# A change to a kernel

A Trainium2 kernel in Tile for eight cores. Each change is traced through the code before it is run; then its result is given, and at the end why.

## The inputs

From the reference program:

~~~python
kernel_name = 'mk_sandwich_d1_jaxref_r8_e8132b'
~~~

The reference program's inputs, by name, type and shape, before any split over the cores:

~~~text
L0_attn_hidden_states: bfloat16 [2, 512, 512]
L0_attn_in_proj_w: bfloat16 [18560, 512]
L0_attn_conv_w: bfloat16 [10240, 1, 4]
L0_attn_conv_b: bfloat16 [10240]
L0_attn_dt_bias: bfloat16 [128]
L0_attn_A_log: bfloat16 [128]
L0_attn_D: bfloat16 [128]
L0_attn_norm_w: bfloat16 [8192]
L0_attn_out_proj_w: bfloat16 [512, 8192]
L0_ffn_base_W: bfloat16 [512, 512]
L0_ffn_gate_W: bfloat16 [28, 512]
L0_ffn_lora_A: bfloat16 [28, 8, 512]
L0_ffn_lora_B: bfloat16 [28, 512, 8]
~~~

## The kernel

This version passes the check below.

~~~python
import concourse.bass as bass
import concourse.tile as tile
from concourse import mybir
ALL = ("core_a", "core_b", "hbm")
BF = mybir.dt.bfloat16
F32 = mybir.dt.float32
U32 = mybir.dt.uint32
AF = mybir.ActivationFunctionType
OP = mybir.AluOpType
GROUPS = [list(range(8))]
def input_shard_spec():
    return {
        "L0_attn_dt_bias": (ALL,),
        "L0_attn_A_log": (ALL,),
        "L0_attn_D": (ALL,),
        "L0_attn_norm_w": (ALL,),
        "L0_attn_out_proj_w": (None, ALL),
    }
def kernel(tc: tile.TileContext, ins: dict, outs: list) -> None:
    nc = tc.nc
    out = outs[0]
    x_in = ins["L0_attn_hidden_states"]
    W = ins["L0_attn_in_proj_w"]
    conv_w = ins["L0_attn_conv_w"]
    conv_b = ins["L0_attn_conv_b"]
    V, S, G, T, Y = nc.vector, nc.scalar, nc.gpsimd, nc.tensor, nc.sync
    EPS = 1e-5
    PE_CONV = {7, 8, 9}
    ET = mybir.EngineType
    RS512 = 512.0 ** -0.5
    with (
        tc.sbuf_pool(name="const", bufs=1) as cp,
        tc.sbuf_pool(name="work", bufs=2) as wp,
        tc.sbuf_pool(name="w1", bufs=1) as w1,
        tc.sbuf_pool(name="w3", bufs=3) as w3,
        tc.psum_pool(name="psA", bufs=8) as psA,
        tc.manual_schedule(engines={ET.PE, ET.Activation, ET.DVE, ET.Pool}),
    ):
        pid = Y.partition_id()
        xt = [cp.tile([128, 4, 512], BF, name=f"xt{b}") for b in range(2)]
        def load_x(b, t0, n):
            S.dma_start(
                out=xt[b][:, t0 : t0 + n, :],
                in_=x_in[b, 128 * t0 : 128 * (t0 + n), :].rearrange("(t p) f -> p t f", p=128),
            )
        alog_bf = cp.tile([128, 16], BF, name="alog_bf")
        dtb_bf = cp.tile([128, 16], BF, name="dtb_bf")
        load_x(0, 0, 2)
        load_x(0, 2, 2)
        S.dma_start(out=alog_bf[:], in_=ins["L0_attn_A_log"][:].partition_broadcast(128))
        load_x(1, 0, 2)
        load_x(1, 2, 2)
        S.dma_start(out=dtb_bf[:], in_=ins["L0_attn_dt_bias"][:].partition_broadcast(128))
        WTdt = cp.tile([128, 4, 16], BF, name="WTdt")
        WTbc = cp.tile([128, 4, 256], BF, name="WTbc")
        WTx = cp.tile([128, 4, 1024], BF, name="WTx")
        WTg = cp.tile([128, 4, 1024], BF, name="WTg")
        def load_wg(q):
            Y.dma_start_transpose(
                out=WTg[:, :, 256 * q : 256 * q + 256],
                in_=W[bass.ds(pid * 1024 + 256 * q, 256), :],
            )
        load_wg(0)
        load_wg(1)
        load_wg(2)
        load_wg(3)
        Y.dma_start_transpose(out=WTbc[:, :, 0:128], in_=W[bass.ds(pid * 128 + 16384, 128), :])
        Y.dma_start_transpose(out=WTbc[:, :, 128:256], in_=W[bass.ds(pid * 128 + 17408, 128), :])
        Y.dma_start_transpose(out=WTdt[:], in_=W[bass.ds(pid * 16 + 18432, 16), :])
        cw_bf = cp.tile([128, 10, 4], BF, name="cw_bf")
        cb_bf = cp.tile([128, 10], BF, name="cb_bf")
        Y.dma_start(out=cw_bf[:, 8, :], in_=conv_w[bass.ds(pid * 128 + 8192, 128), 0, :])
        Y.dma_start(out=cw_bf[:, 9, :], in_=conv_w[bass.ds(pid * 128 + 9216, 128), 0, :])
        Y.dma_start(
            out=cw_bf[:, 0:8, :],
            in_=conv_w[bass.ds(pid * 1024, 1024), 0, :].rearrange("(c p) k -> p c k", p=128),
        )
        with nc.allow_non_contiguous_dma(reason="small per-channel vectors"):
            Y.dma_start(out=cb_bf[:, 8:9], in_=conv_b[bass.ds(pid * 128 + 8192, 128)].unsqueeze(1))
            Y.dma_start(out=cb_bf[:, 9:10], in_=conv_b[bass.ds(pid * 128 + 9216, 128)].unsqueeze(1))
            Y.dma_start(
                out=cb_bf[:, 0:8],
                in_=conv_b[bass.ds(pid * 1024, 1024)].rearrange("(c p) -> p c", p=128),
            )
        for q in range(4):
            Y.dma_start_transpose(
                out=WTx[:, :, 256 * q : 256 * q + 256],
                in_=W[bass.ds(pid * 1024 + (8192 + 256 * q), 256), :],
            )
        ones = cp.tile([128, 128], BF, name="ones")
        ident = cp.tile([128, 128], BF, name="ident")
        Um = cp.tile([128, 128], BF, name="Um")
        SL = cp.tile([128, 128], BF, name="SL")
        V.memset(ones[:], 1.0)
        mhalf = cp.tile([128, 4], F32, name="mhalf")
        V.memset(mhalf[:], -0.5)
        one_c = cp.tile([128, 1], F32, name="one_c")
        V.memset(one_c[:], 1.0)
        G.affine_select(out=ident[:], in_=ones[:], pattern=[[1, 128]], base=0, channel_multiplier=-1,
                        compare_op=OP.is_equal, fill=0.0)
        def rpow(dst, ms_ap, eps):
            p, n = dst.shape[0], dst.shape[1]
            tmp = wp.tile([128, 4], F32, name="rs_tmp", tag="rs_tmp")
            G.tensor_scalar(out=tmp[:p, 0:n], in0=ms_ap, scalar1=eps, scalar2=None, op0=OP.add)
            G.tensor_tensor(out=dst, in0=tmp[:p, 0:n], in1=mhalf[:p, 0:n], op=OP.pow)
        xT = [cp.tile([128, 4, 512], BF, name=f"xT{b}") for b in range(2)]
        ln_mv, ln_rs = {}, {}
        def ln_stats(b, g):
            mv = cp.tile([128, 2, 2], F32, name=f"ln_mv{b}{g}")
            rs = cp.tile([128, 2], F32, name=f"ln_rs{b}{g}")
            for u in range(2):
                st = wp.tile([128, 6], F32, name="ln_st", tag="ln_st")
                V.bn_stats(out=st[:], in_=xt[b][:, 2 * g + u, :])
                V.bn_aggr(out=mv[:, u, :], in_=st[:])
            rpow(rs[:], mv[:, :, 1], EPS)
            ln_mv[b, g], ln_rs[b, g] = mv, rs
        def ln_apply(b, t, dve_evac=False):
            mv, rs, u = ln_mv[b, t // 2], ln_rs[b, t // 2], t % 2
            xh = wp.tile([128, 512], BF, name="xh", tag="xh")
            V.tensor_scalar(out=xh[:], in0=xt[b][:, t, :], scalar1=mv[:, u, 0:1], scalar2=rs[:, u : u + 1],
                            op0=OP.subtract, op1=OP.mult)
            ps = psA.tile([128, 4, 128], BF, name="ps_xT", tag="A")
            for k in range(4):
                T.transpose(ps[:, k, :], xh[:, 128 * k : 128 * k + 128], ident[:])
            if dve_evac:
                V.tensor_copy(out=xT[b][:, :, 128 * t : 128 * t + 128], in_=ps[:])
            else:
                S.activation(xT[b][:, :, 128 * t : 128 * t + 128], ps[:], AF.Copy)
        cw = cp.tile([128, 10, 4], F32, name="cw")
        cb = cp.tile([128, 10], F32, name="cb")
        dtb = cp.tile([128, 16], F32, name="dtb")
        negA = cp.tile([128, 16], F32, name="negA")
        D_f = cp.tile([128, 8], F32, name="D_f")
        nw = cp.tile([128, 8], F32, name="nw")
        D_bf = cp.tile([128, 8], BF, name="D_bf")
        nw_bf = cp.tile([128, 8], BF, name="nw_bf")
        diag = {}
        for ct in sorted(PE_CONV):
            diag[ct] = cp.tile([128, 4, 128], BF, name=f"diag{ct}")
        def make_diag(ct):
            G.affine_select(out=diag[ct][:], in_=cw[:, ct, :].unsqueeze(2).to_broadcast([128, 4, 128]),
                            pattern=[[0, 4], [1, 128]], base=0, channel_multiplier=-1, compare_op=OP.is_equal, fill=0.0)
        z = w1.tile([128, 8, 16], F32, name="dt_z")
        nz = w1.tile([128, 8, 16], F32, name="dt_nz")
        dtl = w1.tile([128, 8, 16], F32, name="dt_l")
        dt = cp.tile([128, 8, 16], F32, name="dt")
        dtA = cp.tile([128, 8, 16], BF, name="dtA")
        ea = cp.tile([128, 3, 8, 16], F32, name="ea")
        wd = cp.tile([128, 8, 16], F32, name="wd")
        def dt_mm():
            ps = psA.tile([128, 8, 16], F32, name="ps_dt", tag="A")
            for b in range(2):
                for t in range(4):
                    for k in range(4):
                        T.matmul(ps[:, 4 * b + t, :], lhsT=xT[b][:, k, 128 * t : 128 * t + 128], rhs=WTdt[:, k, :],
                                 start=(k == 0), stop=(k == 3))
            V.tensor_tensor(out=z[:], in0=ps[:], in1=dtb[:].unsqueeze(1).to_broadcast([128, 8, 16]), op=OP.add)
            V.scalar_tensor_tensor(out=nz[:], in0=z[:], scalar=-1.0, in1=z[:], op0=OP.mult, op1=OP.min)
        def dt_softplus():
            S.activation(nz[:], nz[:], AF.Exp)
            S.activation(dtl[:], nz[:], AF.Ln, bias=one_c[:])
        def dt_decay():
            V.scalar_tensor_tensor(out=dt[:], in0=z[:], scalar=0.0, in1=dtl[:], op0=OP.max, op1=OP.add)
            V.tensor_tensor(out=dtA[:], in0=dt[:], in1=negA[:].unsqueeze(1).to_broadcast([128, 8, 16]), op=OP.mult)
        def dt_cs():
            ps2 = psA.tile([128, 3, 128], F32, name="ps_cs", tag="A")
            for i, m in enumerate((Um, ones, SL)):
                T.matmul(ps2[:, i, :], lhsT=m[:], rhs=dtA[:].rearrange("p a b -> p (a b)"), start=True, stop=True)
            S.activation(ea[:].rearrange("p a b c -> p a (b c)"), ps2[:], AF.Exp)
            V.tensor_tensor(out=wd[:], in0=ea[:, 2, :, :], in1=dt[:], op=OP.mult)
        xcm = [cp.tile([128, 10, 512], BF, name=f"xcm{b}") for b in range(2)]
        xtok = [cp.tile([128, 4, 1024], BF, name=f"xtok{b}") for b in range(2)]
        btok = [cp.tile([128, 4, 128], BF, name=f"btok{b}") for b in range(2)]
        NX = 3
        xraw = [cp.tile([128, 4 + 512], BF, name=f"xraw{i}") for i in range(NX)]
        for i in range(NX):
            V.memset(xraw[i][:, 0:4], 0.0)
        cnt = [0]
        pend = []
        def flush(n=0):
            while len(pend) > n:
                pend.pop(0)()
        def x_done(b, ct):
            if ct < 8:
                Y.dma_start_transpose(out=xtok[b][:, :, 128 * ct : 128 * ct + 128], in_=xcm[b][:, ct, :])
            elif ct == 8:
                Y.dma_start_transpose(out=btok[b][:], in_=xcm[b][:, 8, :])
        def proj_ct(b, ct, dve_first=False, dve_evac=False):
            ps = psA.tile([128, 512], F32, name="ps_x", tag="A")
            for k in range(4):
                w = WTx[:, k, 128 * ct : 128 * ct + 128] if ct < 8 else WTbc[:, k, 128 * (ct - 8) : 128 * (ct - 7)]
                T.matmul(ps[:], lhsT=w, rhs=xT[b][:, k, :], start=(k == 0), stop=(k == 3))
            if ct in PE_CONV:
                xr = xraw[cnt[0] % NX]
                cnt[0] += 1
                if dve_evac:
                    V.tensor_copy(out=xr[:, 4:], in_=ps[:])
                else:
                    S.activation(xr[:, 4:], ps[:], AF.Copy)
                def second():
                    ps2 = psA.tile([128, 512], F32, name="ps_c", tag="A")
                    for k in range(4):
                        T.matmul(ps2[:], lhsT=diag[ct][:, k, :], rhs=xr[:, 1 + k : 513 + k], start=(k == 0),
                                 stop=(k == 3))
                    S.activation(xcm[b][:, ct, :], ps2[:], AF.Silu, bias=cb[:, ct : ct + 1])
                    x_done(b, ct)
            else:
                acc = w3.tile([128, 512], F32, name="cacc", tag="cacc")
                if dve_first:
                    V.tensor_scalar(out=acc[:], in0=ps[:], scalar1=cw[:, ct, 3:4], scalar2=cb[:, ct : ct + 1],
                                    op0=OP.mult, op1=OP.add)
                else:
                    S.activation(acc[:], ps[:], AF.Identity, bias=cb[:, ct : ct + 1], scale=cw[:, ct, 3:4])
                for k in (2, 1, 0):
                    s = 3 - k
                    V.scalar_tensor_tensor(out=acc[:, s:], in0=ps[:, : 512 - s], scalar=cw[:, ct, k : k + 1],
                                           in1=acc[:, s:], op0=OP.mult, op1=OP.add)
                def second():
                    S.activation(xcm[b][:, ct, :], acc[:], AF.Silu)
                    x_done(b, ct)
            pend.append(second)
        gt = [cp.tile([128, 4, 1024], BF, name=f"gt{b}") for b in range(2)]
        def proj_gate(b, t, h):
            ps = psA.tile([128, 512], F32, name="ps_g", tag="A")
            for k in range(4):
                T.matmul(ps[:], lhsT=xT[b][:, k, 128 * t : 128 * t + 128], rhs=WTg[:, k, 512 * h : 512 * h + 512],
                         start=(k == 0), stop=(k == 3))
            S.activation(gt[b][:, t, 512 * h : 512 * h + 512], ps[:], AF.Silu)
        diagD = cp.tile([128, 8, 128], BF, name="diagD")
        WoT = cp.tile([128, 8, 512], BF, name="WoT")
        part = xT
        Rt, xdt, GTmt, Mt, yst, vt, vTt, rrt, zt, dect, state, Lt = ({} for _ in range(12))
        bt = lambda i: (i // 4, i % 4)
        def make_R(i):
            b, t = bt(i)
            Rt[i] = w3.tile([128, 16, 128], BF, name="R", tag="R")
            G.affine_select(out=Rt[i][:], in_=dtA[:, i, :].unsqueeze(2).to_broadcast([128, 16, 128]),
                            pattern=[[0, 16], [1, 128]], base=0, channel_multiplier=-1, compare_op=OP.is_ge, fill=0.0)
        def xv(i):
            b, t = bt(i)
            return xtok[b][:, t, :].rearrange("p (h d) -> p h d", d=64)
        def make_xd(i, eng):
            xdt[i] = w3.tile([128, 16, 64], BF, name="xd", tag="xd")
            eng.tensor_tensor(out=xdt[i][:], in0=xv(i), in1=wd[:, i, :].unsqueeze(2).to_broadcast([128, 16, 64]),
                              op=OP.mult)
        def make_xs(i, eng):
            eng.tensor_tensor(out=xv(i), in0=xv(i), in1=dt[:, i, :].unsqueeze(2).to_broadcast([128, 16, 64]),
                              op=OP.mult)
        def make_dec(i):
            b, t = bt(i)
            if t in (1, 2):
                dect[i] = w1.tile([128, 1024], BF, name="dec", tag="dec")
                for h in range(2):
                    hs = slice(512 * h, 512 * h + 512)
                    G.tensor_tensor(out=dect[i][:, hs].rearrange("p (h d) -> p h d", d=64),
                                    in0=state[i - 1][:, hs].rearrange("p (h d) -> p h d", d=64),
                                    in1=ea[:, 1, i, 8 * h : 8 * h + 8].unsqueeze(2).to_broadcast([128, 8, 64]),
                                    op=OP.mult)
        def do_GT(i):
            b, t = bt(i)
            tok = slice(128 * t, 128 * t + 128)
            ps = psA.tile([128, 128], F32, name="ps_G", tag="A")
            T.matmul(ps[:], lhsT=xcm[b][:, 8, tok], rhs=xcm[b][:, 9, tok], start=True, stop=True)
            GTmt[i] = wp.tile([128, 128], BF, name="GTm", tag="GTm")
            V.tensor_tensor(out=GTmt[i][:], in0=ps[:], in1=Um[:], op=OP.mult)
            Mt[i] = wp.tile([128, 16, 128], BF, name="M", tag="M")
        def do_L(i, q):
            ps = psA.tile([128, 4, 128], F32, name="ps_L", tag="A")
            T.matmul(ps[:], lhsT=SL[:], rhs=Rt[i][:, 4 * q : 4 * q + 4, :], start=True, stop=True)
            Lt[i, q] = ps
        def do_E(i, q):
            ps = Lt[i, q]
            Lt[i, q] = w3.tile([128, 4, 128], BF, name="L", tag="L")
            S.activation(Lt[i, q][:], ps[:], AF.Exp)
        def do_M(i, q):
            V.tensor_tensor(out=Mt[i][:, 4 * q : 4 * q + 4, :], in0=Lt[i, q][:],
                            in1=GTmt[i][:].unsqueeze(1).to_broadcast([128, 4, 128]), op=OP.mult)
        pso_t = {}
        def do_o(i, h):
            b, t = bt(i)
            if t == 0:
                return
            tok = slice(128 * t, 128 * t + 128)
            ps = psA.tile([128, 8, 64], F32, name="ps_o", tag="A")
            T.matmul(ps[:], lhsT=xcm[b][:, 9, tok], rhs=state[i - 1][:, 512 * h : 512 * h + 512], start=True, stop=True)
            pso_t[i, h] = ps
        def do_ysc(i, h):
            b, t = bt(i)
            if t == 0:
                return
            if h == 0:
                yst[i] = w1.tile([128, 1024], BF, name="ysc", tag="ysc")
            V.tensor_tensor(out=yst[i][:, 512 * h : 512 * h + 512].rearrange("p (h d) -> p h d", d=64),
                            in0=pso_t[i, h][:],
                            in1=ea[:, 0, i, 8 * h : 8 * h + 8].unsqueeze(2).to_broadcast([128, 8, 64]), op=OP.mult)
        pss_t = {}
        def do_s(i, h):
            b, t = bt(i)
            if t == 3:
                return
            ps = psA.tile([128, 512], F32, name="ps_s", tag="A")
            T.matmul(ps[:], lhsT=btok[b][:, t, :], rhs=xdt[i][:, 8 * h : 8 * h + 8, :], start=True, stop=True)
            pss_t[i, h] = ps
        def do_Sn(i, h):
            b, t = bt(i)
            if t == 3:
                return
            if h == 0:
                state[i] = wp.tile([128, 1024], BF, name="Sn", tag="Sn")
            hs = slice(512 * h, 512 * h + 512)
            if t > 0:
                V.tensor_tensor(out=state[i][:, hs], in0=pss_t[i, h][:], in1=dect[i][:, hs], op=OP.add)
            else:
                V.tensor_copy(out=state[i][:, hs], in_=pss_t[i, h][:])
        psy_t = {}
        def do_y(i, h):
            b, t = bt(i)
            tok = slice(128 * t, 128 * t + 128)
            ps = psA.tile([128, 512], F32, name="ps_y", tag="A")
            for c in range(4):
                ct = 4 * h + c
                T.matmul(ps[:, 128 * c : 128 * c + 128], lhsT=xcm[b][:, ct, tok], rhs=diagD[:, ct, :],
                         start=(c == 0), stop=False, skip_group_check=True)
            if t > 0:
                T.matmul(ps[:], lhsT=ident[:], rhs=yst[i][:, 512 * h : 512 * h + 512], start=False, stop=False,
                         skip_group_check=True)
            for hh in range(8):
                hd = 8 * h + hh
                T.matmul(ps[:, 64 * hh : 64 * hh + 64], lhsT=Mt[i][:, hd, :], rhs=xv(i)[:, hd, :],
                         start=False, stop=(hh == 7), skip_group_check=True)
            psy_t[i, h] = ps
        def do_v(i, h):
            b, t = bt(i)
            if h == 0:
                vt[i] = wp.tile([128, 1024], BF, name="v", tag="v")
            V.tensor_tensor(out=vt[i][:, 512 * h : 512 * h + 512], in0=psy_t[i, h][:],
                            in1=gt[b][:, t, 512 * h : 512 * h + 512], op=OP.mult)
        pst_t = {}
        def do_T(i):
            ps = psA.tile([128, 8, 128], BF, name="ps_t", tag="A")
            for c in range(8):
                T.transpose(ps[:, c, :], vt[i][:, 128 * c : 128 * c + 128], ident[:])
            pst_t[i] = ps
            vTt[i] = wp.tile([128, 8, 128], BF, name="vT", tag="vT")
        def do_evac(i, split=False):
            if split:
                S.activation(vTt[i][:, 0:4, :], pst_t[i][:, 0:4, :], AF.Copy)
                V.tensor_copy(out=vTt[i][:, 4:8, :], in_=pst_t[i][:, 4:8, :])
            else:
                S.activation(vTt[i][:], pst_t[i][:], AF.Copy)
        ss_t = {}
        def do_sq(i):
            ss_t[i] = wp.tile([128, 1], F32, name="ss", tag="ss")
            sq = w1.tile([128, 1024], BF, name="sq", tag="sq")
            S.activation(sq[:], vt[i][:], AF.Square, scale=1.0 / 32.0, accum_out=ss_t[i][:])
        def do_rr(i):
            rrt[i] = wp.tile([128, 1], F32, name="rr", tag="rr")
            rpow(rrt[i][:], ss_t[i][:], EPS)
        def do_out(i, half):
            if half == 0:
                zt[i] = psA.tile([128, 512], F32, name="ps_z", tag="A")
            for c in range(4 * half, 4 * half + 4):
                T.matmul(zt[i][:], lhsT=vTt[i][:, c, :], rhs=WoT[:, c, :], start=(c == 0), stop=(c == 7))
        def do_part(i):
            b, t = bt(i)
            S.activation(part[b][:, t, :], zt[i][:], AF.Copy, scale=rrt[i][:])
        baseT = cp.tile([128, 4, 512], BF, name="baseT")
        GAT = cp.tile([128, 4, 256], BF, name="GAT")
        gw = cp.tile([28, 512], BF, name="gw")
        lb = cp.tile([128, 4, 224], BF, name="lb")
        lbT = cp.tile([112, 2, 512], BF, name="lbT")
        xown = cp.tile([64, 2, 512], BF, name="xown")
        xoc = cp.tile([64, 2, 512], BF, name="xoc")
        iota_u = cp.tile([128, 28], mybir.dt.int32, name="iota_u")
        iota_f = cp.tile([128, 28], F32, name="iota_f")
        def ffn_loads():
            Y.dma_start_transpose(out=baseT[:], in_=ins["L0_ffn_base_W"][:, :])
            Y.dma_start_transpose(out=GAT[:, :, 0:224], in_=ins["L0_ffn_lora_A"][:, :, :].rearrange("e r d -> (e r) d"))
            Y.dma_start(out=gw[:], in_=ins["L0_ffn_gate_W"][:, :])
            lbv = ins["L0_ffn_lora_B"][:, :, :].rearrange("e (c p) r -> p c e r", p=128)
            for c in range(4):
                Y.dma_start(out=lb[:, c, :].rearrange("p (e r) -> p e r", r=8), in_=lbv[:, c, :, :])
            for b in range(2):
                for t in range(4):
                    Y.dma_start(out=xown[16 * t : 16 * t + 16, b, :],
                                in_=x_in[b, bass.ds(pid * 16 + 128 * t, 16), :])
        wsum = cp.tile([128, 16], F32, name="wsum")
        bsum = cp.tile([128, 4], F32, name="bsum")
        def scale_wo(ct):
            S.activation(WoT[:, ct, :], WoT[:, ct, :], AF.Copy, scale=nw[:, ct : ct + 1],
                         accum_out=wsum[:, ct : ct + 1])
        def center_wo():
            G.tensor_scalar(out=wsum[:, 8:16], in0=wsum[:, 0:8], scalar1=1.0 / 512.0, scalar2=None, op0=OP.mult)
            for ct in range(8):
                V.tensor_scalar(out=WoT[:, ct, :], in0=WoT[:, ct, :], scalar1=wsum[:, 8 + ct : 9 + ct],
                                scalar2=None, op0=OP.subtract)
        lbs = {}
        def ffn_prep_t():
            ps = psA.tile([128, 4, 32], BF, name="ps_gw", tag="A")
            for k in range(4):
                T.transpose(ps[:, k, 0:28], gw[:, 128 * k : 128 * k + 128], ident[:28, :28])
            V.tensor_copy(out=GAT[:, :, 224:252], in_=ps[:, :, 0:28])
            for j in range(2):
                ps = psA.tile([128, 4, 128], BF, name="ps_lb", tag="A")
                for c in range(4):
                    T.transpose(ps[:112, c, :], lb[:, c, 112 * j : 112 * j + 112], ident[:])
                sm = wp.tile([112, 1], F32, name="lbs", tag="lbs")
                S.activation(lbT[:, j, :], ps[:112].rearrange("p c o -> p (c o)"), AF.Copy, accum_out=sm[:])
                lbs[j] = sm
        def ffn_prep_c():
            for j in range(2):
                sm = lbs[j]
                V.tensor_scalar(out=sm[:], in0=sm[:], scalar1=1.0 / 512.0, scalar2=None, op0=OP.mult)
                V.tensor_scalar(out=lbT[:, j, :], in0=lbT[:, j, :], scalar1=sm[:], scalar2=None, op0=OP.subtract)
        def ffn_prep_b():
            for k in range(4):
                V.tensor_scalar(out=baseT[:, k, :], in0=baseT[:, k, :], scalar1=1.0, scalar2=0.0, op0=OP.mult,
                                op1=OP.add, accum_out=bsum[:, k : k + 1])
            V.tensor_scalar(out=bsum[:], in0=bsum[:], scalar1=1.0 / 512.0, scalar2=None, op0=OP.mult)
            for k in range(4):
                V.tensor_scalar(out=baseT[:, k, :], in0=baseT[:, k, :], scalar1=bsum[:, k : k + 1], scalar2=None,
                                op0=OP.subtract)
        def xown_prep():
            G.iota(iota_u[:], pattern=[[1, 28]], base=0, channel_multiplier=0)
            V.tensor_copy(out=iota_f[:], in_=iota_u[:])
            for b in range(2):
                st = wp.tile([64, 6], F32, name="xo_st", tag="xo_st")
                mv = wp.tile([64, 2], F32, name="xo_mv", tag="xo_mv")
                V.bn_stats(out=st[:], in_=xown[:, b, :])
                V.bn_aggr(out=mv[:], in_=st[:])
                V.tensor_scalar(out=xoc[:, b, :], in0=xown[:, b, :], scalar1=mv[:, 0:1], scalar2=None, op0=OP.subtract)
        red = [cp.tile([64, 512], BF, name=f"red{b}") for b in range(2)]
        fin = [cp.tile([64, 512], BF, name=f"fin{b}") for b in range(2)]
        every = xt
        def reduce_scatter(b):
            with tc.collective(replica_groups=GROUPS, shared_outs=[red[b][:]], shared_ins=[part[b][:]], sems=1) as cc:
                (recv,) = cc.sems
                inc = cc.remote_dma_broadcast_einops(red[b][:], part[b][:], remote_sem=recv,
                                                     reduce="R (S q) t f -> S (t q) f", op=OP.add)
                cc.wait_inc(recv, inc, acquire=[red[b][:]], acquire_for_writing=[part[b][:]])
        def gather(b):
            with tc.collective(replica_groups=GROUPS, shared_outs=[every[b][:]], sems=1) as cc:
                (recv,) = cc.sems
                inc = cc.remote_dma_broadcast_einops(every[b][:], fin[b][:], remote_sem=recv,
                                                     repeat="R (t q) f -> S (R q) t f", sizes={"q": 16})
                cc.wait_inc(recv, inc, acquire=[every[b][:]])
            Y.dma_start(out=out[b, :, :].rearrange("(t p) f -> p t f", p=128), in_=every[b][:])
        class Tail:
            def __init__(self, b):
                self.b = b
                self.w = {n: cp.tile([64, 1], F32, name=f"{n}_{b}") for n in
                          ("ms1", "rs1", "ms2", "rs2", "e3", "ms3", "s3", "df", "ex", "p0")}
            def sqacc(self, src, dst):
                j = w1.tile([128, 1024], BF, name="sq", tag="sq")
                S.activation(j[:64, 0:512], src, AF.Square, scale=RS512, accum_out=dst)
            def s1(self):
                w, b = self.w, self.b
                self.sqacc(red[b][:], w["ms1"][:])
                rpow(w["rs1"][:], w["ms1"][:], EPS)
            def s2(self):
                w, b = self.w, self.b
                self.x1c = w1.tile([64, 512], BF, name="x1c", tag="x1c")
                V.scalar_tensor_tensor(out=self.x1c[:], in0=red[b][:], scalar=w["rs1"][:], in1=xoc[:, b, :],
                                       op0=OP.mult, op1=OP.add)
                ps = psA.tile([128, 4, 64], BF, name="ps_x2", tag="A")
                for k in range(4):
                    T.transpose(ps[:, k, :], self.x1c[:, 128 * k : 128 * k + 128], ident[:64, :64])
                self.x2T = wp.tile([128, 4, 64], BF, name="x2T", tag="x2T")
                V.tensor_copy(out=self.x2T[:], in_=ps[:])
                self.sqacc(self.x1c[:], w["ms2"][:])
                rpow(w["rs2"][:], w["ms2"][:], EPS)
                G.tensor_scalar(out=w["e3"][:], in0=w["ms2"][:], scalar1=EPS, scalar2=EPS, op0=OP.add, op1=OP.mult)
            def s3(self):
                self.psg = psA.tile([64, 32], F32, name="ps_lg", tag="A")
                for k in range(4):
                    T.matmul(self.psg[:, 0:28], lhsT=self.x2T[:, k, :], rhs=GAT[:, k, 224:252], start=(k == 0),
                             stop=(k == 3))
                self.psr = psA.tile([64, 224], F32, name="ps_r", tag="A")
                for k in range(4):
                    T.matmul(self.psr[:], lhsT=self.x2T[:, k, :], rhs=GAT[:, k, 0:224], start=(k == 0), stop=(k == 3))
                self.psb = psA.tile([64, 512], F32, name="ps_b", tag="A")
                for k in range(4):
                    T.matmul(self.psb[:], lhsT=self.x2T[:, k, :], rhs=baseT[:, k, :], start=(k == 0), stop=False)
            def s4(self):
                w, b = self.w, self.b
                lg = wp.tile([64, 28], F32, name="lg", tag="lg")
                V.tensor_copy(out=lg[:], in_=self.psg[:, 0:28])
                m8 = wp.tile([64, 8], F32, name="m8", tag="m8")
                V.max(out=m8[:], in_=lg[:])
                V.tensor_tensor(out=w["df"][:], in0=m8[:, 1:2], in1=m8[:, 0:1], op=OP.subtract)
                S.activation(w["ex"][:], w["df"][:], AF.Exp, scale=w["rs2"][:])
                i8 = wp.tile([64, 8], U32, name="i8", tag="i8")
                V.max_index(out=i8[:], in_max=m8[:], in_values=lg[:])
                if8 = wp.tile([64, 8], F32, name="if8", tag="if8")
                V.tensor_copy(out=if8[:], in_=i8[:])
                g1 = wp.tile([64, 28], F32, name="g1", tag="g1")
                V.tensor_scalar(out=g1[:], in0=iota_f[:64], scalar1=if8[:, 1:2], scalar2=w["ex"][:], op0=OP.is_equal,
                                op1=OP.mult)
                V.tensor_scalar(out=w["p0"][:], in0=w["ex"][:], scalar1=0.5, scalar2=0.5, op0=OP.mult, op1=OP.add)
                g0 = wp.tile([64, 28], F32, name="g0", tag="g0")
                V.scalar_tensor_tensor(out=g0[:], in0=iota_f[:64], scalar=if8[:, 0:1], in1=g1[:], op0=OP.is_equal,
                                       op1=OP.add)
                V.reciprocal(out=w["p0"][:], in_=w["p0"][:])
                hg = wp.tile([64, 224], BF, name="hg", tag="hg")
                V.scalar_tensor_tensor(out=hg[:].rearrange("p (e r) -> p e r", r=8),
                                       in0=self.psr[:].rearrange("p (e r) -> p e r", r=8), scalar=w["p0"][:],
                                       in1=g0[:].unsqueeze(2).to_broadcast([64, 28, 8]), op0=OP.mult, op1=OP.mult)
                self.hg = hg
                self.x1f = w1.tile([64, 512], F32, name="x1f", tag="x1f")
                V.scalar_tensor_tensor(out=self.x1f[:], in0=red[b][:], scalar=w["rs1"][:], in1=xown[:, b, :],
                                       op0=OP.mult, op1=OP.add)
            def s5(self):
                psh = psA.tile([112, 2, 64], BF, name="ps_h", tag="A")
                for j in range(2):
                    T.transpose(psh[:, j, :], self.hg[:, 112 * j : 112 * j + 112], ident[:64, :64])
                hT = wp.tile([112, 2, 64], BF, name="hT", tag="hT")
                V.tensor_copy(out=hT[:], in_=psh[:])
                self.hT = hT
            def s6(self):
                for j in range(2):
                    T.matmul(self.psb[:], lhsT=self.hT[:, j, :], rhs=lbT[:, j, :], start=False, stop=(j == 1))
                self.sqacc(self.psb[:], self.w["ms3"][:])
                rpow(self.w["s3"][:], self.w["ms3"][:], self.w["e3"][:])
            def s7(self):
                V.scalar_tensor_tensor(out=fin[self.b][:], in0=self.psb[:], scalar=self.w["s3"][:], in1=self.x1f[:],
                                       op0=OP.mult, op1=OP.add)
        eA = cp.tile([128, 16], F32, name="eA")
        warm = cp.tile([128, 512], BF, name="warm")
        V.memset(warm[:], 0.0)
        def keep_warm(n):
            ps = psA.tile([128, 512], F32, name="ps_w", tag="A")
            for _ in range(n):
                T.matmul(ps[:], lhsT=warm[:, 0:128], rhs=warm[:], start=True, stop=True)
        keep_warm(13)
        S.activation(eA[:], alog_bf[:], AF.Exp)
        ln_stats(0, 0)
        ln_stats(0, 1)
        ln_apply(0, 0)
        ln_apply(0, 1)
        ln_apply(0, 2)
        ln_apply(0, 3)
        G.affine_select(out=Um[:], in_=ones[:], pattern=[[1, 128]], base=0, channel_multiplier=-1,
                        compare_op=OP.is_ge, fill=0.0)
        G.affine_select(out=SL[:], in_=ones[:], pattern=[[-1, 128]], base=0, channel_multiplier=1,
                        compare_op=OP.is_gt, fill=0.0)
        proj_gate(0, 0, 0)
        proj_gate(0, 0, 1)
        ln_stats(1, 0)
        ln_stats(1, 1)
        proj_gate(0, 1, 0)
        proj_gate(0, 1, 1)
        for t in range(4):
            ln_apply(1, t)
        V.tensor_copy(out=dtb[:], in_=dtb_bf[:])
        V.tensor_scalar(out=negA[:], in0=eA[:], scalar1=-1.0, scalar2=None, op0=OP.mult)
        V.tensor_copy(out=cw[:], in_=cw_bf[:])
        V.tensor_copy(out=cb[:], in_=cb_bf[:])
        make_diag(8)
        make_diag(9)
        with nc.allow_non_contiguous_dma(reason="small per-channel vectors"):
            dv = ins["L0_attn_D"][:].rearrange("(c two) -> two c", two=2)
            G.dma_start(out=D_bf[0:64, :], in_=dv[0, :].partition_broadcast(64))
            G.dma_start(out=D_bf[64:128, :], in_=dv[1, :].partition_broadcast(64))
            G.dma_start(out=nw_bf[:], in_=ins["L0_attn_norm_w"][:].rearrange("(c p) -> p c", p=128))
        dt_mm()
        dt_softplus()
        proj_ct(0, 8, dve_evac=True)
        proj_ct(0, 9, dve_evac=True)
        dt_decay()
        proj_ct(0, 0, dve_first=True)
        dt_cs()
        flush(1)
        make_R(0)
        make_R(1)
        G.tensor_copy(out=nw[:], in_=nw_bf[:])
        G.tensor_copy(out=D_f[:], in_=D_bf[:])
        make_diag(7)
        gates = [(b, t, h) for b in range(2) for t in range(4) for h in range(2)][4:]
        seq = ("X01 P07 X02 g X03 g X04 g X05 g X06 g P18 X10 P19 X11 P17 X12 g X13 g X14 g X15 g X16 g g g").split()
        for item in seq:
            if item == "g":
                proj_gate(*gates.pop(0))
                continue
            b, ct = int(item[1]), int(item[2])
            proj_ct(b, ct)
            flush(1)
            if item == "X03":
                make_R(2)
                for c in range(8):
                    G.affine_select(out=diagD[:, c, :], in_=D_f[:, c : c + 1].to_broadcast([128, 128]),
                                    pattern=[[1, 128]], base=0, channel_multiplier=-1, compare_op=OP.is_equal,
                                    fill=0.0)
            if item == "X05":
                Y.dma_start_transpose(out=WoT[:], in_=ins["L0_attn_out_proj_w"][:, :])
                ffn_loads()
            if item == "P18":
                for i in range(3):
                    make_xd(i, G)
                    make_xs(i, G)
                make_xs(3, G)
            if item in ("X12", "X13", "X14", "X15"):
                scale_wo(2 * (ct - 2))
                scale_wo(2 * (ct - 2) + 1)
        flush(0)
        center_wo()
        tails = [Tail(0), Tail(1)]
        POOL = {0: [(make_R, 3), (make_xd, 4, G), (make_xs, 4, G)], 1: [(make_R, 4)], 2: [(make_R, 5)],
                3: [(make_xs, 5, G), (make_R, 6)], 4: [(make_R, 7), (make_xs, 6, G)], 5: [(make_xs, 7, G)]}
        do_GT(0)
        for q in range(4):
            do_L(0, q)
            do_E(0, q)
            if q < 2:
                do_M(0, q)
        for i in range(8):
            n = i + 1
            make_dec(i)
            if i > 0:
                do_evac(i - 1)
            do_M(i, 2)
            do_o(i, 0)
            do_o(i, 1)
            do_ysc(i, 0)
            do_ysc(i, 1)
            do_M(i, 3)
            if n < 8:
                do_GT(n)
                do_L(n, 0)
                do_E(n, 0)
            do_s(i, 0)
            do_s(i, 1)
            do_Sn(i, 0)
            do_Sn(i, 1)
            if n < 8:
                do_L(n, 1)
                do_E(n, 1)
                do_M(n, 0)
                do_M(n, 1)
            if i > 0:
                do_sq(i - 1)
                do_rr(i - 1)
            do_y(i, 0)
            do_v(i, 0)
            if i == 3:
                make_xd(5, V)
            if i == 4:
                make_xd(6, V)
            if i > 0:
                do_out(i - 1, 0)
            do_y(i, 1)
            do_v(i, 1)
            if i > 0:
                do_out(i - 1, 1)
                do_part(i - 1)
            if n < 8:
                for q in (2, 3):
                    do_L(n, q)
                    do_E(n, q)
            for f, *a in POOL.get(i, []):
                f(*a)
            do_T(i)
            if i == 2:
                ffn_prep_t()
                xown_prep()
            if i == 3:
                ffn_prep_c()
                ffn_prep_b()
            if i == 4:
                reduce_scatter(0)
            if i == 5:
                tails[0].s1()
            if i == 6:
                tails[0].s2()
                tails[0].s3()
        do_evac(7, split=True)
        do_sq(7)
        do_out(7, 0)
        do_out(7, 1)
        do_rr(7)
        do_part(7)
        reduce_scatter(1)
        tails[0].s4()
        tails[0].s5()
        tails[0].s6()
        tails[0].s7()
        gather(0)
        for st in ("s1", "s2", "s3", "s4", "s5", "s6", "s7"):
            getattr(tails[1], st)()
        gather(1)
~~~

## The check

Each version is built for the chip and then run in the instruction-level simulator with its race detector on. The run must end, and the outputs must be finite and agree with the reference within bounds. A version can fail by a data race, a semaphore race, a deadlock, NaN or inf, wrong values, a read of memory that it has not written, or a refusal by the build. The simulator fills memory that was never written with NaN and refuses most reads of bytes that still belong to an earlier tile. Tile gives a tile its slot at its first write; tiles of one tag take their slots in the order in which the code first writes them, while other ready work may be reordered; a deadlock over slots is found when the kernel is built. The race detector takes semaphore waits and drains, with what follows from them, as order. Queue order serves between TensorE's matmuls and transposes, except in the row-tile case below; on another engine it does not order a compute instruction's write after an earlier compute instruction's read, whatever the distance. It also counts as data races, when nothing orders them, two engines on one PSUM bank and 32-partition quadrant, reads included; two matmuls from different row tiles of one tiling mode into one bank and quadrant; and two Pool instructions in which different Q7 cores both read or both write the same 16 partitions, the cores being counted from each operand's start partition. A wait on an engine's compute instruction covers its earlier compute instructions. Most reads of SBUF or PSUM bytes last written under another tensor's name are refused, padding included.

## Change 1, to the kernel above

~~~diff
--- before.py
+++ after.py
@@ -577,13 +577,19 @@
         make_diag(7)
         gates = [(b, t, h) for b in range(2) for t in range(4) for h in range(2)][4:]
         seq = ("X01 P07 X02 g X03 g X04 g X05 g X06 g P18 X10 P19 X11 P17 X12 g X13 g X14 g X15 g X16 g g g").split()
+        nwo = [0]
         for item in seq:
             if item == "g":
                 proj_gate(*gates.pop(0))
                 continue
             b, ct = int(item[1]), int(item[2])
             proj_ct(b, ct)
-            flush(1)
+            flush(2)
+            if item == "X02":
+                Y.dma_start_transpose(out=WoT[:], in_=ins["L0_attn_out_proj_w"][:, :])
+            if item in ("X05", "X06", "P18", "X10", "P19", "X11", "P17", "X12"):
+                scale_wo(nwo[0])
+                nwo[0] += 1
             if item == "X03":
                 make_R(2)
                 for c in range(8):
@@ -591,16 +597,12 @@
                                     pattern=[[1, 128]], base=0, channel_multiplier=-1, compare_op=OP.is_equal,
                                     fill=0.0)
             if item == "X05":
-                Y.dma_start_transpose(out=WoT[:], in_=ins["L0_attn_out_proj_w"][:, :])
                 ffn_loads()
             if item == "P18":
                 for i in range(3):
                     make_xd(i, G)
                     make_xs(i, G)
                 make_xs(3, G)
-            if item in ("X12", "X13", "X14", "X15"):
-                scale_wo(2 * (ct - 2))
-                scale_wo(2 * (ct - 2) + 1)
         flush(0)
         center_wo()
         tails = [Tail(0), Tail(1)]
~~~

### Trace

1. Hunks in order.
- A counter `nwo = [0]` is added.
- `flush(1)` in the loop becomes `flush(2)`. It touches `pend`, the tag `cacc` (3 slots), `xraw` (3 buffers), the `psA` slots, and the times at which `xcm`, `xtok` and `btok` are written.
- The transposing load of `WoT` moves from item X05 to X02.
- `scale_wo` moves from pairs at X12..X15 to one call at each of eight items from X05 to X12, indexed by `nwo[0]`.
- The old load and the old scaling are removed.

2. `nwo` and the scaling. The items listed are X05, X06, P18, X10, P19, X11, P17, X12, which is eight names, each once in `seq`. So `scale_wo` runs with 0..7, covering `WoT[:, 0..7, :]` and `wsum[:, 0:8]`. It reads `nw`, written by `G.tensor_copy(out=nw[:], in_=nw_bf[:])` before the loop, and `WoT`, loaded in the code at X02 before X05. `center_wo()` still follows the loop. Tracked tile accesses give the waits, so this place closes.

3. Could the earlier `WoT` transpose collide with another transposing stream? It is issued from `Y`, as are the other transposes in this code, and the Trainium skill's DMA page makes SP's transposes one stream. No second stream is introduced. ACT waits for it at X05, and nothing that this DMA needs lies after that on ACT. Closed.

4. The pending list, by hand. Before the loop, `proj_ct(0, 8)`, `proj_ct(0, 9)` and `proj_ct(0, 0)` leave three entries, and the unchanged `flush(1)` there leaves [00]. In the loop:
- X01: [00,01], nothing runs.
- P07: [00,01,07], 00 runs, leaving [01,07].
- X02: 01 runs, leaving [07,02].
- X03: 07 runs, leaving [02,03].
- X04: 02 runs, leaving [03,04].
- X05: 03 runs, leaving [04,05].
- X06: 04 runs, leaving [05,06].
- P18: 05 runs, leaving [06,18].
- X10: 06 runs, leaving [18,10].

Last trip, X16: [15,16] remain, and `flush(0)` empties them.

5. Does depth two exhaust slots? At most three entries exist at once, just after `proj_ct`. `cacc` has three slots. A fourth accumulator, such as X04's, takes a slot whose `S.activation(xcm[b][:, ct, :], acc[:], AF.Silu)` was already issued. The `xraw` order is 8→0, 9→1, 07→2, 18→0, 19→1, 17→2. The `second` of (0,8) ran before the loop and that of 07 ran at X03, so each reader precedes its overwrite. A pending entry holds no `psA` tile: the evacuation or the last `V.scalar_tensor_tensor` has already been issued, and `ps_c` is allocated inside `second`. No slot cycle appears.

6. Which consumers in the loop rely on flushed work? At X03, `make_R(2)` reads `dtA`, and `diagD` reads `D_f`, both written before the loop. At P18 the code runs `make_xd(i, G)` and `make_xs(i, G)` for i = 0, 1, 2, then `make_xs(3, G)`. Each takes `xv(i)`, that is `xtok[0][:, t, :]` over all 1024 columns, so it needs all of ct 0..7 of batch 0.

7. Who has written those columns by then? The writer is `Y.dma_start_transpose(out=xtok[b][:, :, 128 * ct : 128 * ct + 128], ...)` in `x_done`, called only by `second`. By step 4, at P18 the seconds of 00, 01, 07, 02, 03, 04 and 05 have run. That of 06 is still pending, in [06,18]. With `flush(1)`, P18 would have left only [18], with 06 done.

8. So `xtok[0][:, :, 768:896]` has no write in program order before `make_xd(0, G)` reads it. Tile derives dependencies from accesses in traced order, so no wait on the later write can arise: the DMA for ct 6 is traced at X10 and becomes a write after these reads. Does anything else write those bytes? `xtok` is a `cp` tile with one allocation, no memset touches it, and the in-place output of `make_xs` comes after `make_xd`. Nothing fills them. The tile as a whole has a slot, since other columns were written, so the build need not object.

9. Consequences. Pool instruction `make_xd(0, G)` takes 128 unwritten columns, heads 12 and 13, holding the simulator's NaN fill. `xdt[0]` would carry NaN into the `state` matmuls, and the late DMA would also overwrite the `dt`-scaled values in `xtok`. On every schedule the read comes first, because the later write must wait for it.

10. Other consumers: `do_GT`, `do_s` and `do_y` follow `flush(0)`, and the batch 1 uses of `xtok` come in the main loop, so every queued write is traced before them.

11. Weighing: one certain fault, the read of unwritten `xtok` columns at P18, ahead of any NaN in an output. The forecast is a read of never-written memory; the same event could be reported as NaN on the way.

Verdict before the run: it reads memory that it has not written, or goes out of bounds (chance of passing: 3 in 100).

### Result

The version read memory that it had not written, or went out of bounds.

~~~text
concourse.bass_interp.WorkerFailure: Worker process crashed during simulation: 1 (exit code 1), 2 (exit code 1), 3 (exit code 1), 4 (exit code 1), 5 (exit code 1), 6 (exit code 1), 7 (exit code 1), 8 (exit code 1)
Worker 1 raised RuntimeError: Attempt to read data for sbuf tensor xtok0_178 (id: 44) accessed memory that's partially uninitialized
(The other workers' errors are in this exception's `raised`, and on stderr.)
~~~

## Trying a fix

Steps 7 to 9 found this fault. The message's xtok0_178 is xtok[0]; its uninitialized part is columns 768:896, whose ct 6 transpose is still pending at P18. The repair must issue that entry before make_xd(0, G); a flush(1) inside the P18 block does, keeping depth two elsewhere.

~~~diff
--- before.py
+++ after.py
@@ -600,4 +600,5 @@
                 ffn_loads()
             if item == "P18":
+                flush(1)
                 for i in range(3):
                     make_xd(i, G)
~~~

At P18 the list [06,18] becomes [18], so all eight column blocks of xtok[0] are written before the Pool reads. X10 then leaves [18,10], the same as in the trace, and later items are unchanged. At most three entries are ever pending, so the 3 cacc slots and 3 xraw buffers suffice. Batch 1 is read only after flush(0). The earlier WoT load and scaling had no run behind them, a small remaining risk. Chance of passing: 94 in 100.

The patched version passed the check.

The pass confirms that the printed code, with the entry for ct 6 issued before the P18 block, meets the check; the patched version was not run on a chip. The patch cures the fault: the missing write is now traced before its readers. It gives up depth two at that one item, where 06 is issued one item sooner. Placing the block of `make_xd` and `make_xs` calls after a later item's flush would also serve.

## Why change 1 failed

Tile takes dependencies from accesses in the order in which the code makes them, so a write traced after a read becomes a later write and no wait can protect that read. Before change 1, `flush(1)` in the loop left only [18] pending at P18, and that protected the same lines.

On a chip the values would be wrong as well (not run): `make_xd` would take stale bytes for heads 12 and 13, and the late transpose would put unscaled values over what `make_xs` wrote. That follows from the code.

The trace in hindsight. Steps 4, 6 and 7 decided it, and they hold when recounted. The message confirms the tile and the partial initialisation; it does not print the instruction, so `make_xd(0, G)` as the reader is likely, being the first access of `xtok[0]` in that block. The pass of the patched version, which keeps `flush(2)` at the loop's items, the early `WoT` load and the single `scale_wo` calls, settles in the simulator the doubts closed in steps 2 and 5, the last of them with one item's depth reduced, and the waiting of ACT in step 3. A collision of two transposing streams is not among the faults that the check lists, so that part of step 3 rests on the code, in which every transposing DMA is issued from `Y`. Step 5 gives X04's as an example of a fourth accumulator; it is the fifth, after those of 00, 01, 02 and 03, and it takes the slot of 01, whose `second` ran at X02, so the conclusion of that step stands. Step 8's remark that the build need not object is borne out, since the failure came during simulation.

To carry over. When a change defers queued work by one more item, list what is still pending at each fixed point where a consumer is issued, and check that every byte the consumer reads has its write traced before it.
